# A change to a kernel

A Trainium2 kernel in raw Bass. Each change is traced through the code before it is run; then its result is given, and at the end why.

## The inputs

From the reference program:

~~~python
kernel_name = 'mk_xattn_seq_d2_seqx_r4_e066d5'
~~~

The reference program's inputs, by name, type and shape:

~~~text
x: float32 [8, 256, 512]
ctx_2048: float32 [8, 256, 512]
mask_1x1xSxS2_fc1: float32 [1, 1, 256, 256]
mask_Bx1xSxS2_ff1: float32 [8, 1, 256, 256]
mask_Bx1xSxS2_ff0: float32 [8, 1, 256, 256]
L0_xattn_ln1_s: float32 [512]
L0_xattn_ln1_b: float32 [512]
L0_xattn_w_qkv: float32 [512, 1536]
L0_xattn_b_qkv: float32 [1536]
L0_xattn_w_ao: float32 [512, 512]
L0_xattn_b_ao: float32 [512]
L0_xattn_ln2_s: float32 [512]
L0_xattn_ln2_b: float32 [512]
L0_xattn_w_q: float32 [512, 512]
L0_xattn_b_q: float32 [512]
L0_xattn_w_kv: float32 [512, 1024]
L0_xattn_b_kv: float32 [1024]
L0_xattn_w_co: float32 [512, 512]
L0_xattn_b_co: float32 [512]
L0_xattn_ln3_s: float32 [512]
L0_xattn_ln3_b: float32 [512]
L0_xattn_w1: float32 [512, 2048]
L0_xattn_b1: float32 [2048]
L0_xattn_w2: float32 [2048, 512]
L0_xattn_b2: float32 [512]
L1_xattn_Wq: float32 [512, 512]
L1_xattn_bq: float32 [512]
L1_xattn_Wk: float32 [512, 128]
L1_xattn_bk: float32 [128]
L1_xattn_Wv: float32 [512, 128]
L1_xattn_bv: float32 [128]
L1_xattn_Wo: float32 [512, 512]
L1_xattn_bo: float32 [512]
L1_xattn_gamma: float32 [512]
L1_xattn_beta: float32 [512]
~~~

## The kernel

This version passes the check below. Parts that the changes do not touch are left out, as marked.

~~~python
from collections import namedtuple
from contextlib import ExitStack, contextmanager
import concourse.bass as bass
import numpy as np
from concourse import mybir
F32 = mybir.dt.float32
F32R = mybir.dt.float32r
ALU = mybir.AluOpType
ACT = mybir.ActivationFunctionType
P = 128
BATCHES, TOKENS, D = 8, 256, 512
TOK = TOKENS // P
KT = D // P
# ... lines 14 to 19 stand in the diff
GELU_C, GELU_A = 0.7978845608028654, 0.044715
def at(batch, per, extra=0):
    r, k = batch
    return r * (2 * per) + (k * per + extra)
def wait(eng, sem, value):
    if not isinstance(value, int) or value > 0:
        eng.wait_ge(sem, value)
def passed(eng, sem, value, count):
    wait(eng, sem, value)
    if not isinstance(value, int):
        eng.sem_inc(count, 1)
def nxt(batch):
    return batch[0], batch[1] + 1
def prv(batch):
    return batch[0], batch[1] - 1
# ... lines 35 to 45 left out
def passes(nc, out, stationary, moving, first, last):
    (sh, sl), (mh, ml) = stationary, moving
    nc.tensor.matmul(out, sh, mh, start=first, stop=False)
    nc.tensor.matmul(out, sh, ml, start=False, stop=False)
    return nc.tensor.matmul(out, sl, mh, start=False, stop=last)
def chunks_of(w, high, low, rows, at_col, scale=None):
    n = w.shape[1]
    for k in range(rows // P):
        for c in range(0, n, 512):
# ... lines 55 to 73 stand in the diff
    return vector.rearrange("(a n) -> a n", a=1).broadcast_to([P, n])
def attention_stage(nc, ctx, name, shared, out, *, q_src, weights, biases, norm, mask, mask_kind,
                    enc, heads, kv_heads, first_stage=False):
    x, mean, rstd, stats, ident, banks = (shared[n] for n in ("x", "mean", "rstd", "stats", "ident", "banks"))
# ... lines 78 to 108 stand in the diff
    prob = sb("prob", [P, PROBS, TOK, TOKENS])
    ring = prob[:, :, :, :].rearrange("p s t n -> p s (t n)")
# ... lines 111 to 166 stand in the diff
    block = ctx.enter_context(nc.Block())
# ... lines 168 to 175 stand in the diff
            for b in range(BATCHES):
                sp.dma_start(x[:, TOK * b:TOK * (b + 1), :],
# ... lines 178 to 184 stand in the diff
            src = rows[n] if isinstance(n, int) else rows[bass.ds(n, 1)].rearrange("a p d -> (a p) d")
            sp.dma_start(enc_in[:, :], src).then_inc(s.enc_loaded, 16)
        def load_mask(b):
            n = at(b, 1)
            src = mask[0:1] if mask_kind == "shared" else mask[bass.ds(n, 1)] if not isinstance(n, int) else mask[n:n + 1]
# ... lines 190 to 221 stand in the diff
                load_enc(p, 1)
            for u in order:
                stack(u, p)
        over_batches(sp, step)
    @block.gpsimd
    def _(pool):
        if first_stage:
            nc.gpsimd.memset(ident[:, :], 0.0).then_inc(shared["ident_in"], 1)
            pool.wait_ge(shared["ident_in"], 1)
# ... lines 231 to 246 stand in the diff
            buf = p[1] % mask_bufs
            pool.wait_ge(s.mask_loaded, at(p, 16, 16) if mask_kind != "shared" else 16)
            pool.sem_inc(s.pool_passed, 1)
            a, c = (1.0, -10000.0) if multiply else (0.0, -1.0)
            nc.gpsimd.tensor_scalar(offset[:, buf, :, :], masks[:, buf, :, :], a, c, ALU.subtract,
                                    ALU.mult).then_inc(s.offset_in, 1)
        def bias_x(b):
            wait(pool, s.normed, at(b, TOK, TOK))
            for t in range(TOK):
                tile = x[:, bass.ds(at(b, TOK, t), 1), :] if not isinstance(at(b, 1), int) else x[:, at(b, TOK, t):at(b, TOK, t) + 1, :]
                nc.gpsimd.tensor_tensor(tile, tile, o_bias[:, :].rearrange("p (a d) -> p a d", a=1),
# ... lines 258 to 285 stand in the diff
        act.wait_ge(s.neg_bias, 1)
        def high(j, p):
            u = uses[j]
            bank = proj_bank[j % 2]
            act.wait_ge(s.proj_done, at(p, NP, j + 1))
            if u[0] in ("turn_x", "turn_enc"):
# ... lines 292 to 311 stand in the diff
        def evacuate(u, b):
            act.wait_ge(s.turned, at(b, NU, u + 1))
            if u % QUAD < 2:
# ... lines 315 to 362 stand in the diff
                    src = xn[:, t, :]
                else:
                    pe.wait_ge(s.enc_loaded, at(p, 16 * TOK, 16 * (t + 1)))
# ... lines 366 to 399 stand in the diff
            wait(pe, s.pt_odd if u % 2 else s.pt_even, at(b, NU // 2, u // 2))
            for kt in range(TOK):
                for t in range(TOK):
                    c = kt * TOKENS + t * P
                    ins = nc.tensor.transpose(pt_bank[u % 2][:, c:c + P], prob[:, u % PROBS, t, kt * P:(kt + 1) * P], ident[:, :])
            ins.then_inc(s.turned, 1)
        def times_values(q, b):
            g = q // QPG
            pe.wait_ge(s.pt_even, at(b, NU // 2, 2 * (q + 1)))
            pe.wait_ge(s.pt_odd, at(b, NU // 2, 2 * (q + 1)))
# ... lines 410 to 415 left out
            for kt in range(TOK):
                for i in range(QUAD):
                    u = q * QUAD + i
                    h = head_of(u)
                    if small:
                        c = HD * (1 - q % 2)
                        v = value[:, b[1] % 2, kt, h // REP, c:c + 2 * HD]
                    else:
                        v = value[:, b[1] % 2, kt, h * HD:(h + 1) * HD]
# ... lines 425 to 462 stand in the diff
        if norm:
            if first_stage:
                for i in range(TILES):
                    if i % TOK == 0:
                        dve.wait_ge(s.x_in, 16 * BATCHES)
# ... lines 468 to 479 stand in the diff
        def tile_of(arr, n):
            return arr[:, n:n + 1] if isinstance(n, int) else arr[:, bass.ds(n, 1)]
        def normalise(t, p):
            wait(dve, s.proj_done, at(prv(p), NP, index[("turn_x", 1)] + 1))
            n = at(p, TOK, t)
            src = x[:, n:n + 1, :] if isinstance(n, int) else x[:, bass.ds(n, 1), :]
# ... lines 486 to 488 left out
            else:
                ins = nc.vector.tensor_copy(dst, src)
            ins.then_inc(s.normed, 1)
        def low(j, p):
            u = uses[j]
            bank = proj_bank[j % 2]
# ... lines 495 to 504 stand in the diff
                return
            dve.wait_ge(s.high_done, at(p, NH, highs.index(u) + 1))
            if u[0] in ("turn_x", "turn_enc"):
                c = slice(u[1] * P, (u[1] + 1) * P)
# ... lines 509 to 517 stand in the diff
            ins.then_inc(s.proj_free, 1)
        def add_out(t, b):
            dve.wait_ge(s.out_done, at(b, TOK, t + 1))
# ... lines 521 to 527 stand in the diff
            n = at(b, TOK, t)
            tile = x[:, n, :] if isinstance(n, int) else x[:, bass.ds(n, 1), :]
            st = stats[:, n, :] if isinstance(n, int) else stats[:, bass.ds(n, 1), :]
            nc.vector.bn_stats(st, tile).then_inc(s.stats_done, 1)
# ... lines 532 to 597 stand in the diff
    done = shared["moments_done"]
    for i in range(TILES):
        nc.vector.bn_aggr(moments[:, i, :], stats[:, i, :]).then_inc(done, 1)
    shared["n_moments"] += TILES
    nc.vector.wait_ge(done, shared["n_moments"])
    nc.vector.tensor_copy(mean[:, :], moments[:, :, 0])
    return nc.vector.tensor_scalar(rstd[:, :], moments[:, :, 1], eps, None, ALU.add)
def mlp_stage(nc, ctx, shared, w1, b1, w2, b2, norm):
    x, mean, rstd, stats, ident, banks = (shared[n] for n in ("x", "mean", "rstd", "stats", "ident", "banks"))
    F = w1.shape[1]
    FT = F // P
    PAIRS = FT // 2
    HELD = 4
    def sb(n, shape, dt=F32):
        return ctx.enter_context(nc.sbuf_tensor(f"mlp_{n}", shape, dt))
# ... lines 613 to 615 left out
    xt_hi, xt_lo = sb("xt_hi", [P, KT, TOKENS], F32R), sb("xt_lo", [P, KT, TOKENS], F32R)
    ring = sb("ring", [P, STAGED, 2 * TOKENS])
# ... lines 618 to 621 left out
    hid_bank, out_bank, turn_bank = banks[0:4], [banks[4], banks[7]], banks[5:7]
# ... lines 623 to 627 left out
    chunks = (list(chunks_of(w1, w1_hi, w1_lo, D, 0)) + list(chunks_of(w2, w2_hi, w2_lo, F, 0, 0.5)))
# ... lines 629 to 638 left out
        for dst, src in ((b1_col[:, :], b1.rearrange("(j p) -> p j", p=P)), (b2_row[:, :], row_of(b2, D)),
                         (n_scale[:, :], row_of(norm[0], D)), (n_bias[:, :], row_of(norm[1], D))):
# ... lines 641 to 767 left out
        def normalise(t, p):
            wait(dve, s.turned, at(p, 2))
            n = at(p, TOK, t)
            src = x[:, n:n + 1, :] if isinstance(n, int) else x[:, bass.ds(n, 1), :]
            nc.vector.tensor_scalar(xn[:, t:t + 1, :], src, tile_of(mean, n), tile_of(rstd, n), ALU.subtract,
                                    ALU.mult).then_inc(s.normed, 1)
# ... lines 774 to 801 left out
    scale = ctx.enter_context(nc.sbuf_tensor("last_scale", [P, D], F32))
    bias = ctx.enter_context(nc.sbuf_tensor("last_bias", [P, D], F32))
# ... lines 804 to 841 left out
        before = set(nc.free_semaphores)
# ... lines 843 to 854 left out
def build(nc, a, out):
    with ExitStack() as ctx:
        shared = {"x_dram": a["x"]}
        for n, shape in (("x", [P, TILES, D]), ("mean", [P, TILES]), ("rstd", [P, TILES]),
                         ("stats", [P, TILES, 6]), ("moments", [P, TILES, 2]), ("ident", [P, P])):
            shared[n] = ctx.enter_context(nc.sbuf_tensor(n, shape, F32))
        shared["banks"] = [ctx.enter_context(nc.psum_tensor(f"bank{i}", [P, 512], F32)) for i in range(8)]
        shared["ident_in"] = ctx.enter_context(nc.semaphore("ident_in"))
        shared["moments_done"] = ctx.enter_context(nc.semaphore("moments_done"))
# ... lines 864 to 866 left out
        qkv, bqkv, kv, bkv = L0["w_qkv"], L0["b_qkv"], L0["w_kv"], L0["b_kv"]
# ... lines 868 to 896 left out
    for name, value in inputs.items():
# ... lines 898 to 904 left out
~~~

## The check

Each version is built for the chip and then run in the instruction-level simulator with its race detector on. The run must end, and the outputs must be finite and agree with the reference within bounds. A version can fail by a data race, a semaphore race, a deadlock, NaN or inf, wrong values, a read of memory that it has not written, or a refusal by the build. The simulator fills memory that was never written with NaN and refuses most reads of bytes that still belong to an earlier tile.

## Change 1, to the kernel above

~~~diff
--- before.py
+++ after.py
@@ -14,6 +14,7 @@
 TILES = BATCHES * TOK
 GROUPS = D // P
 QUAD = 4
+ROWS = 32
 PROBS = 4
 STAGED = 4
 BIG = 3.0e38
@@ -55,19 +56,22 @@
             m = min(512, n - c)
             yield (w[k * P:(k + 1) * P, c:c + m], high[:, k, at_col + c:at_col + c + m],
                    low[:, k, at_col + c:at_col + c + m], scale)
-def load_chunks(sp, chunks, ring, s):
-    for n, (src, _, _, _) in enumerate(chunks):
+def load_chunks(sp, chunks, ring, s, start=0, end=None):
+    for n, (src, _, _, _) in list(enumerate(chunks))[start:end]:
         wait(sp, s.w_split, n - STAGED + 1)
         sp.dma_start(ring[:, n % STAGED, 0:src.shape[1]], src).then_inc(s.w_in[n % STAGED], 16)
-def high_chunks(nc, act, chunks, ring, s):
-    for n, (src, high, _, scale) in enumerate(chunks):
+def landed(ring, n, shape):
+    chunk = ring[:, n % STAGED, 0:int(np.prod(shape[1:]))]
+    return chunk if len(shape) == 2 else chunk.rearrange("p (g c) -> p g c", g=shape[1])
+def high_chunks(nc, act, chunks, ring, s, start=0, end=None):
+    for n, (src, high, _, scale) in list(enumerate(chunks))[start:end]:
         act.wait_ge(s.w_in[n % STAGED], 16 * (n // STAGED + 1))
-        nc.scalar.activation(high, ring[:, n % STAGED, 0:src.shape[1]], ACT.Copy,
+        nc.scalar.activation(high, landed(ring, n, high.shape), ACT.Copy,
                              scale=1.0 if scale is None else scale).then_inc(s.w_high, 1)
-def low_chunks(nc, dve, chunks, ring, s):
-    for n, (src, high, low, scale) in enumerate(chunks):
+def low_chunks(nc, dve, chunks, ring, s, start=0, end=None):
+    for n, (src, high, low, scale) in list(enumerate(chunks))[start:end]:
         dve.wait_ge(s.w_high, n + 1)
-        nc.vector.scalar_tensor_tensor(out=low, in0=ring[:, n % STAGED, 0:src.shape[1]],
+        nc.vector.scalar_tensor_tensor(out=low, in0=landed(ring, n, high.shape),
                                        scalar=1.0 if scale is None else scale, in1=high.bitcast(F32),
                                        op0=ALU.mult, op1=ALU.subtract).then_inc(s.w_split, 1)
 def row_of(vector, n):
@@ -78,31 +82,32 @@
     HD = D // heads
     KVD = kv_heads * HD
     REP = heads // kv_heads
-    K = 3 * HD
+    K = 3 * ROWS
     NU = heads
     NQ = NU // QUAD
     PER_GROUP = P // HD
+    CLASSES = P // ROWS
+    HALF = NU // 2
     QPG = PER_GROUP // QUAD
     QS = -1.0 / float(np.sqrt(HD))
     multiply = mask_kind != "added"
     mask_bufs = 1 if mask_kind == "shared" else 2
     small = HD < 32
     LAG = 3
+    TAIL = LAG + 3
     def sb(n, shape, dt=F32):
         return ctx.enter_context(nc.sbuf_tensor(f"{name}_{n}", shape, dt))
     q_w, k_w, v_w, o_w = weights
     q_b, k_b, v_b, o_b = biases
-    KB = KVD // P
-    cols = {"q": 0, "k": D, "v": D + KVD, "o": D + 2 * KVD}
-    NC = 2 * D + 2 * KVD
+    cols = {"q": 0, "k": D, "o": 2 * D, "v": 3 * D}
+    NC = 3 * D + KVD
     w_hi, w_lo = sb("w_hi", [P, KT, NC], F32R), sb("w_lo", [P, KT, NC], F32R)
     xn = sb("xn", [P, TOK, D])
     enc_in = sb("enc_in", [P, D]) if enc is not None else None
     xt_hi, xt_lo = sb("xt_hi", [P, KT, TOKENS], F32R), sb("xt_lo", [P, KT, TOKENS], F32R)
-    part_hi, part_lo = sb("part_hi", [P, 2, 2, TOKENS], F32R), sb("part_lo", [P, 2, 2, TOKENS], F32R)
-    q_stack = sb("q_stack", [K, heads, TOKENS], F32R)
-    k_bufs = 2 if small else 1
-    k_stack = sb("k_stack", [K, k_bufs, kv_heads, TOKENS], F32R)
+    part_slots = 4 if small else 2
+    part_hi, part_lo = (sb(n, [P, part_slots, 2, TOKENS], F32R) for n in ("part_hi", "part_lo"))
+    q_stack, k_stack = (sb(n, [K, D // ROWS, TOKENS], F32R) for n in ("q_stack", "k_stack"))
     value = sb("value", [P, 2, TOK, kv_heads, 3 * HD]) if small else sb("value", [P, 2, TOK, D])
     masks = sb("masks", [P, mask_bufs, TOK, TOKENS])
     offset = sb("offset", [P, mask_bufs, TOK, TOKENS]) if multiply else masks
@@ -111,56 +116,87 @@
     neg_max, sums, inv = (sb(n, [P, PROBS, TOK]) for n in ("neg_max", "sums", "inv"))
     prob_t = sb("prob_t", [P, 2 * QUAD, TOK, TOKENS])
     ctx_hi, ctx_lo = sb("ctx_hi", [P, GROUPS, TOKENS], F32R), sb("ctx_lo", [P, GROUPS, TOKENS], F32R)
-    q_bias, k_bias = sb("q_bias", [P, GROUPS]), sb("k_bias", [P, KB])
+    q_bias, k_bias = sb("q_bias", [P, GROUPS]), sb("k_bias", [P, GROUPS])
     v_bias, o_bias = sb("v_bias", [P, KVD]), sb("o_bias", [P, D])
     if norm:
         n_scale, n_bias = sb("n_scale", [P, D]), sb("n_bias", [P, D])
     score_bank, pt_bank = banks[0:2], banks[2:4]
     ctx_bank, proj_bank = [banks[4], banks[7]], banks[5:7]
+    def out_bank(t):
+        return proj_bank[(out_at + t) % 2][:, :]
     w_in = [ctx.enter_context(nc.semaphore(f"{name}_w_in{i}")) for i in range(STAGED)]
     stacked = {}
     s = semaphores(nc, ctx, name, """
         const_in w_high w_split x_in neg_bias value_zero stats_in std_in rstd_in
         normed scaled affine enc_loaded mask_loaded offset_in
-        proj_done high_done proj_free scores_done masked maxed exp_done inv_done prob_done
+        proj_done high_done proj_free scores_done masked k_bias_zero weight_zero maxed exp_done inv_done prob_done
         turned pt_even pt_odd pv_done ctx_high ctx_split out_done x_biased out_added stats_done
         sp_passed pool_passed dve_passed""", w_in=w_in, stacked=stacked)
-    uses = []
-    if enc is not None:
-        uses += [("turn_enc", 0), ("turn_enc", 1)]
+    if small:
+        table = [("turn_x", 0, 3, 3, None), ("turn_x", 1, 4, 4, None), ("q", 0, 6, 7, 0), ("q", 1, 8, 9, 1),
+                 ("turn_enc", 0, 10, 10, None), ("turn_enc", 1, 12, 12, None), ("k", 0, 17, 19, 2),
+                 ("k", 1, 21, 23, 3), ("v", 0, 24, 25, None), ("v", 1, 26, 27, None)]
+        out_slots, out_at, ctx_slots = (12, 13, 14, 15), 6, (17, 20, 28, 36)
+    elif enc is not None:
+        table = [("turn_x", 0, 3, 3, None), ("turn_x", 1, 4, 4, None), ("q", 0, 5, 6, 0), ("q", 1, 7, 8, 1),
+                 ("turn_enc", 0, 9, 9, None), ("turn_enc", 1, 9, 9, None), ("k", 0, 10, 11, 0),
+                 ("k", 1, 14, 15, 0), ("v", 0, 16, 17, None), ("v", 1, 18, 19, None)]
+        out_slots, out_at, ctx_slots = (11, 12, 12, 13), 7, (14, 15, 17, 20)
     else:
-        uses += [("turn_x", 0), ("turn_x", 1)]
-    uses += [("v", 0)] if small else [("v", 0), ("v", 1)]
-    uses += [("k", 0)] if small else [("k", 0), ("k", 1)]
-    if enc is not None:
-        uses += [("turn_x", 0), ("turn_x", 1)]
-    uses += [("q", 0), ("q", 1)]
+        table = [("turn_x", 0, 3, 3, None), ("turn_x", 1, 4, 4, None), ("k", 0, 5, 6, 0), ("q", 0, 7, 8, 1),
+                 ("k", 1, 12, 13, 0), ("q", 1, 14, 15, 1), ("v", 0, 16, 17, None), ("v", 1, 18, 19, None)]
+        out_slots, out_at, ctx_slots = (9, 10, 11, 12), 4, (13, 14, 16, 20)
+    uses = [u[:2] for u in table]
+    halves = [u[2:4] for u in table]
+    part_slot = {u[:2]: u[4] for u in table if u[4] is not None}
     NP = len(uses)
     assert NP % 2 == 0
     index = {u: j for j, u in enumerate(uses)}
     highs = [u for u in uses if u[0] != "v"]
     NH = len(highs)
     parts = [u for u in uses if u[0] in "qk"]
+    order = sorted(parts, key=lambda u: (u[1], index[u]))
     stacked.update({u: ctx.enter_context(nc.semaphore(f"{name}_stacked_{u[0]}{u[1]}")) for u in parts})
-    blocks = {u: min(2, KB) if u[0] == "k" else 2 for u in parts}
-    n_dma = {u: 3 * PER_GROUP for u in parts}
-    gap = (NU - 3) / (NP + 1)
-    slot_of = {j: int(3 + (j + 1) * gap) for j in range(NP)}
-    slot_of[NP - 1] = NU + 1
-    SLOTS = NU + LAG + 3
-    def uses_at(t):
-        return [j for j in range(NP) if slot_of[j] == t]
+    N_DMA = 3 * CLASSES
+    N_CONST = 7 if small else 6 if norm else 4
+    def in_slot(t, slot, b, attend, finish):
+        if slot == t and attend:
+            return [b]
+        if slot == t + NU and finish:
+            return [prv(b)]
+        return []
+    def halves_at(t, b, project, finish):
+        late = [(j, half, b) for j in range(NP) for half in range(2) if halves[j][half] == t + NU and finish]
+        return late + [(j, half, nxt(b)) for j in range(NP) for half in range(2) if halves[j][half] == t and project]
+    def evacuated_at(t, b, project, finish):
+        slots = [halves[j][1] + (0 if "turn" in uses[j][0] else 1) for j in range(NP)]
+        late = [(j, b) for j in range(NP) if slots[j] == t + NU and finish]
+        return late + [(j, nxt(b)) for j in range(NP) if slots[j] == t and project]
+    def unit_at(t, lag, b, attend, finish):
+        if t >= lag:
+            return [(t - lag, b)] if attend else []
+        return [(t - lag + NU, prv(b))] if finish else []
     def head_of(u):
         if not small:
             return u
         g, r = divmod(u, PER_GROUP)
         return g * PER_GROUP + 2 * (r % QUAD) + r // QUAD
-    def units_before(u):
-        kind, pair = u
-        return 0 if kind == "k" and small else (pair + 1) * 2 * PER_GROUP
-    chunks = []
-    for key, w, sc in (("v", v_w, None), ("k", k_w, None), ("q", q_w, QS), ("o", o_w, None)):
-        chunks += list(chunks_of(w, w_hi, w_lo, D, cols[key], sc))
+    key_order = list(dict.fromkeys(u[0] for u in uses if u[0] in "qkv")) + ["o"]
+    w_of = {"q": q_w, "k": k_w, "v": v_w, "o": o_w}
+    chunks, chunk_end, chunk_start = [], {}, {}
+    for key in key_order:
+        chunk_start[key] = len(chunks)
+        if small and key == "k":
+            for k in range(KT):
+                views = [part[:, k, D:2 * D].rearrange("p (g c) -> p g c", g=kv_heads) for part in (w_hi, w_lo)]
+                for c in (0, 3 * HD):
+                    chunks.append((k_w[k * P:(k + 1) * P, :], views[0][:, :, c:c + HD], views[1][:, :, c:c + HD], None))
+        else:
+            chunks += list(chunks_of(w_of[key], w_hi, w_lo, D, cols[key], QS if key == "q" else None))
+        chunk_end[key] = len(chunks)
+    split_before = {0: [key_order[0]]}
+    for key, nxt_key in zip(key_order, key_order[1:]):
+        split_before.setdefault(index[(key, 0)], []).append(nxt_key)
     def w_part(key, k, a, b):
         c = cols[key]
         return w_hi[:, k, c + a:c + b], w_lo[:, k, c + a:c + b]
@@ -168,8 +204,15 @@
     @block.sync
     def _(sp):
         small_in = [(q_bias[:, :], q_b.rearrange("(j p) -> p j", p=P)),
-                    (k_bias[:, :], k_b.rearrange("(j p) -> p j", p=P)),
                     (v_bias[:, :], row_of(v_b, KVD)), (o_bias[:, :], row_of(o_b, D))]
+        if small:
+            sp.wait_ge(s.k_bias_zero, 1)
+            for half in range(2):
+                for c in (0, 3 * HD):
+                    small_in.append((k_bias[64 * half + c:64 * half + c + HD, :],
+                                     k_b.rearrange("(j g d) -> g d j", g=2, d=HD)[half]))
+        else:
+            small_in.append((k_bias[:, :], k_b.rearrange("(j p) -> p j", p=P)))
         if norm:
             small_in += [(n_scale[:, :], row_of(norm[0], D)), (n_bias[:, :], row_of(norm[1], D))]
         if first_stage:
@@ -178,7 +221,6 @@
                              shared["x_dram"][b].rearrange("(t p) d -> p t d", p=P)).then_inc(s.x_in, 16)
         for dst, src in small_in:
             sp.dma_start(dst, src, allow_slow_non_contiguous=True).then_inc(s.const_in, 16)
-        load_chunks(sp, chunks, ring, s)
         def load_enc(b, t):
             rows = enc.rearrange("b (t p) d -> (b t) p d", p=P)
             n = at(b, TOK, t)
@@ -190,32 +232,37 @@
             sp.dma_start(masks[:, b[1] % mask_bufs, :, :],
                          src.rearrange("a b (t p) n -> p (a b t) n", p=P)).then_inc(s.mask_loaded, 16)
         def stack(u, p):
-            j, slot = index[u], parts.index(u) % 2
-            passed(sp, s.proj_free, at(p, NP, j + 1), s.sp_passed)
-            before = units_before(u)
-            passed(sp, s.scores_done, at(prv(p), NU, before), s.sp_passed)
-            for r in range(PER_GROUP):
+            passed(sp, s.proj_free, at(p, NP, index[u] + 1), s.sp_passed)
+            passed(sp, s.scores_done, at(prv(p), NU, (u[1] + 1) * HALF), s.sp_passed)
+            stack_of = q_stack if u[0] == "q" else k_stack
+            for r in range(CLASSES):
                 for part in range(3):
                     low = part == (1 if u[0] == "q" else 2)
-                    src = (part_lo if low else part_hi)[r * HD:(r + 1) * HD, slot, 0:blocks[u], :]
-                    if u[0] == "q" or not small:
-                        dst = q_stack if u[0] == "q" else k_stack[:, 0]
-                        h = 2 * PER_GROUP * u[1] + r
-                        dst = dst[part * HD:(part + 1) * HD, h:h + PER_GROUP * (blocks[u] - 1) + 1:PER_GROUP, :]
-                    else:
-                        dst = k_stack[part * HD:(part + 1) * HD, p[1] % 2, r:r + 1, :]
+                    src = (part_lo if low else part_hi)[r * ROWS:(r + 1) * ROWS, part_slot[u], :, :]
+                    g = 2 * CLASSES * u[1] + r
+                    dst = stack_of[part * ROWS:(part + 1) * ROWS, g:g + CLASSES + 1:CLASSES, :]
                     sp.dma_start(dst.bitcast(F32), src.bitcast(F32)).then_inc(s.stacked[u], 16)
         def step(b, attend, project, finish):
             if not project:
                 return
             p = nxt(b)
-            order = parts if small else [("k", 0), ("q", 0), ("k", 1), ("q", 1)]
+            if not attend:
+                load_mask(p)
+                if enc is not None:
+                    load_enc(p, 0)
+                load_chunks(sp, chunks, ring, s, 0, chunk_end[key_order[1]])
+                if enc is not None:
+                    sp.wait_ge(s.proj_done, index[("turn_enc", 0)] + 1)
+                    load_enc(p, 1)
+                load_chunks(sp, chunks, ring, s, chunk_end[key_order[1]], None)
+                for u in order:
+                    stack(u, p)
+                return
             if enc is not None:
                 passed(sp, s.proj_done, at(prv(p), NP, index[("turn_enc", 1)] + 1), s.sp_passed)
                 load_enc(p, 0)
-            if mask_kind != "shared" or not attend:
-                if attend:
-                    passed(sp, s.maxed, at(b, NU, 0), s.sp_passed)
+            if mask_kind != "shared":
+                passed(sp, s.maxed, at(b, NU, 0), s.sp_passed)
                 load_mask(p)
             if enc is not None:
                 passed(sp, s.proj_done, at(p, NP, index[("turn_enc", 0)] + 1), s.sp_passed)
@@ -231,16 +278,18 @@
             nc.gpsimd.affine_select(out=ident[:, :], in_=ident[:, :], compare_op=ALU.not_equal, fill=1.0,
                                     base=0, pattern=[[-1, P]], channel_multiplier=1).then_inc(shared["ident_in"], 1)
         if small:
+            nc.gpsimd.memset(k_bias[:, :], 0.0).then_inc(s.k_bias_zero, 1)
+            nc.gpsimd.memset(w_hi[:, :, D:2 * D].bitcast(F32), 0.0).then_inc(s.weight_zero, 1)
+            nc.gpsimd.memset(w_lo[:, :, D:2 * D].bitcast(F32), 0.0).then_inc(s.weight_zero, 1)
             nc.gpsimd.memset(value[:, :, :, :, :], 0.0).then_inc(s.value_zero, 1)
-        pool.wait_ge(s.const_in, 16 * (6 if norm else 4))
+        pool.wait_ge(s.const_in, 16 * N_CONST)
         nc.gpsimd.tensor_scalar(q_bias[:, :], q_bias[:, :], QS, None, ALU.mult).then_inc(s.neg_bias, 1)
-        def affine(p):
-            if not norm:
-                return
-            for t in range(TOK):
+        def affine(p, i):
+            t = i // 2
+            if i % 2 == 0:
                 pool.wait_ge(s.normed, at(p, TOK, t + 1))
                 nc.gpsimd.tensor_tensor(xn[:, t, :], xn[:, t, :], n_scale[:, :], ALU.mult).then_inc(s.scaled, 1)
-            for t in range(TOK):
+            else:
                 pool.wait_ge(s.scaled, at(p, TOK, t + 1))
                 nc.gpsimd.tensor_tensor(xn[:, t, :], xn[:, t, :], n_bias[:, :], ALU.add).then_inc(s.affine, 1)
         def offsets(p):
@@ -258,28 +307,29 @@
                                         ALU.add).then_inc(s.x_biased, 1)
         def step(b, attend, project, finish):
             p = nxt(b)
-            if not attend:
-                if project:
-                    offsets(p)
-                    affine(p)
-                return
-            for t in range(SLOTS):
-                if 1 <= t <= NU:
-                    u = t - 1
-                    pool.wait_ge(s.inv_done, at(b, NU, u + 1))
+            if not attend and project:
+                if norm:
+                    for i in range(2 * TOK):
+                        affine(p, i)
+                offsets(p)
+            for t in range(NU if attend else 1):
+                for u, ub in unit_at(t, 1, b, attend, finish):
+                    pool.wait_ge(s.inv_done, at(ub, NU, u + 1))
                     pr = prob[:, u % PROBS, :, :]
                     nc.gpsimd.tensor_tensor(pr, pr, inv[:, u % PROBS, :].rearrange("p (t a) -> p t a", a=1)
                                             .broadcast_to([P, TOK, TOKENS]), ALU.mult).then_inc(s.prob_done, 1)
-                if t == 1 and project:
-                    affine(p)
-                if t == 4 and project and mask_kind != "shared":
+                if norm and attend and project and t < 2 * TOK:
+                    affine(p, t)
+                if t == 5 and project and mask_kind != "shared":
                     offsets(p)
-                if t == 6:
+                if t == 8:
                     bias_x(b)
         over_batches(pool, step)
     @block.scalar
     def _(act):
-        high_chunks(nc, act, chunks, ring, s)
+        if small:
+            act.wait_ge(s.weight_zero, 2)
+        high_chunks(nc, act, chunks, ring, s, 0, chunk_end[key_order[0]])
         if norm:
             act.wait_ge(s.stats_in, 1)
             nc.scalar.activation(rstd[:, :], rstd[:, :], ACT.Sqrt).then_inc(s.std_in, 1)
@@ -292,20 +342,12 @@
                 nc.scalar.activation(xt_hi[:, :, u[1] * P:(u[1] + 1) * P], bank[:, :].rearrange("p (k t) -> p k t", k=KT),
                                      ACT.Copy).then_inc(s.high_done, 1)
                 return
-            i = parts.index(u)
-            slot = i % 2
-            if i >= 2:
-                v = parts[i - 2]
-                wait(act, s.stacked[v], at(p, 16 * n_dma[v], 16 * n_dma[v]))
-            else:
-                v = parts[len(parts) - 2 + i] if len(parts) % 2 == 0 else None
-                if v is None:
-                    for v in parts:
-                        wait(act, s.stacked[v], at(prv(p), 16 * n_dma[v], 16 * n_dma[v]))
-                else:
-                    wait(act, s.stacked[v], at(prv(p), 16 * n_dma[v], 16 * n_dma[v]))
+            slot = part_slot[u]
+            same = [v for v in parts if part_slot[v] == slot]
+            v = same[same.index(u) - 1]
+            wait(act, s.stacked[v], at(p if index[v] < index[u] else prv(p), 16 * N_DMA, 16 * N_DMA))
             bias = q_bias if u[0] == "q" else k_bias
-            for m in range(blocks[u]):
+            for m in range(2):
                 ins = nc.scalar.activation(part_hi[:, slot, m, :], bank[:, m * TOKENS:(m + 1) * TOKENS], ACT.Identity,
                                            bias=bias[:, 2 * u[1] + m:2 * u[1] + m + 1])
             ins.then_inc(s.high_done, 1)
@@ -315,48 +357,52 @@
                 wait(act, s.pv_done, at(b, NQ, u // QUAD - 1))
             nc.scalar.activation(prob_t[:, u % (2 * QUAD), :, :].rearrange("p t n -> p (t n)"), pt_bank[u % 2][:, :],
                                  ACT.Copy).then_inc(s.pt_odd if u % 2 else s.pt_even, 1)
+        def exponentials(u, b):
+            act.wait_ge(s.maxed, at(b, NU, u + 1))
+            for h in range(TOK):
+                pr = prob[:, u % PROBS, h, :]
+                ins = nc.scalar.activation(pr, pr, ACT.Exp, bias=neg_max[:, u % PROBS, h:h + 1], scale=-1.0,
+                                           accum_out=sums[:, u % PROBS, h:h + 1])
+            ins.then_inc(s.exp_done, 1)
+        def context_high(g, b):
+            act.wait_ge(s.pv_done, at(b, NQ, (g + 1) * QPG))
+            wait(act, s.out_done, at(b, TOK))
+            nc.scalar.activation(ctx_hi[:, g, :], ctx_bank[g % 2][:, 0:TOKENS], ACT.Copy).then_inc(s.ctx_high, 1)
         def step(b, attend, project, finish):
-            p = nxt(b)
-            if not attend:
-                if project:
-                    for j in range(NP):
-                        if uses[j] in highs:
-                            high(j, p)
+            if not attend and project:
+                for j in range(NP):
+                    for key in split_before.get(j, [])[1 if j == 0 else 0:]:
+                        high_chunks(nc, act, chunks, ring, s, chunk_start[key], chunk_end[key])
+                    if uses[j] in highs:
+                        high(j, nxt(b))
                 return
-            for t in range(SLOTS + 1):
-                if project:
-                    for j in uses_at(t - 1):
-                        if uses[j] in highs:
-                            high(j, p)
-                u = t - LAG
-                if 0 <= u < NU and (not small or u % 2 == 0):
-                    evacuate(u, b)
-                if t < NU:
-                    act.wait_ge(s.maxed, at(b, NU, t + 1))
-                    for h in range(TOK):
-                        pr = prob[:, t % PROBS, h, :]
-                        ins = nc.scalar.activation(pr, pr, ACT.Exp, bias=neg_max[:, t % PROBS, h:h + 1], scale=-1.0,
-                                                   accum_out=sums[:, t % PROBS, h:h + 1])
-                    ins.then_inc(s.exp_done, 1)
-                q = (t - 8) // QUAD if t >= 8 and (t - 8) % QUAD == 0 else None
-                if q is not None and q < NQ and (q + 1) % QPG == 0:
-                    g = q // QPG
-                    act.wait_ge(s.pv_done, at(b, NQ, q + 1))
-                    wait(act, s.out_done, at(b, TOK))
-                    nc.scalar.activation(ctx_hi[:, g, :], ctx_bank[g % 2][:, 0:TOKENS], ACT.Copy).then_inc(s.ctx_high, 1)
+            for t in range(NU if attend else TAIL):
+                for u, ub in unit_at(t, LAG, b, attend, finish):
+                    if not small or u % 2 == 0:
+                        evacuate(u, ub)
+                if attend:
+                    exponentials(t, b)
+                for j, p in evacuated_at(t, b, project, finish and attend):
+                    if uses[j] in highs:
+                        high(j, p)
+                for g in range(GROUPS):
+                    for gb in in_slot(t, ctx_slots[g], b, attend, finish):
+                        context_high(g, gb)
         over_batches(act, step)
     @block.tensor
     def _(pe):
-        pe.wait_ge(s.w_split, len(chunks))
         if first_stage:
             pe.wait_ge(shared["ident_in"], 2)
-        def project_use(j, p):
+        def project_use(j, half, p):
             u = uses[j]
             bank = proj_bank[j % 2]
-            wait(pe, s.proj_free, at(p, NP, j - 1))
-            if j < 2:
-                wait(pe, s.out_added, at(prv(p), TOK, j + 1 - TOK))
+            if half == 0:
+                wait(pe, s.proj_free, at(p, NP, j - 1))
+                if out_at <= j < out_at + TOK:
+                    wait(pe, s.out_added, at(prv(prv(p)), TOK, j - out_at + 1))
             if u[0] in ("turn_x", "turn_enc"):
+                if half == 1:
+                    return
                 t = u[1]
                 if u[0] == "turn_x":
                     pe.wait_ge(s.affine if norm else s.normed, at(p, TOK, t + 1))
@@ -366,34 +412,36 @@
                     src = enc_in[:, :]
                 for k in range(KT):
                     ins = nc.tensor.transpose(bank[:, k * P:(k + 1) * P], src[:, k * P:(k + 1) * P], ident[:, :])
-            elif u[0] == "v":
-                pe.wait_ge(s.proj_free, at(p, NP, j if small or u[1] == 0 else j - 1))
-                for t in (range(TOK) if small else [u[1]]):
-                    for k in range(KT):
-                        rows = xt_hi[:, k, t * P:(t + 1) * P], xt_lo[:, k, t * P:(t + 1) * P]
-                        c = t * KVD if small else 0
-                        ins = passes(nc, bank[:, c:c + KVD], rows, w_part("v", k, 0, KVD), k == 0, k == KT - 1)
+                ins.then_inc(s.proj_done, 1)
+                return
+            if half == 0:
+                turned = index[("turn_enc" if enc is not None and u[0] in "kv" else "turn_x", 1)]
+                pe.wait_ge(s.proj_free, at(p, NP, turned + 1))
+                if isinstance(p[0], int) and p == (0, 0):
+                    pe.wait_ge(s.w_split, chunk_end[u[0]])
+            if u[0] == "v":
+                for k in range(half * KT // 2, (half + 1) * KT // 2):
+                    rows = xt_hi[:, k, u[1] * P:(u[1] + 1) * P], xt_lo[:, k, u[1] * P:(u[1] + 1) * P]
+                    ins = passes(nc, bank[:, 0:KVD], rows, w_part("v", k, 0, KVD), k == 0, k == KT - 1)
             else:
-                if u[0] == "q" and u[1] == 0:
-                    pe.wait_ge(s.proj_free, at(p, NP, index[("turn_x", 1)] + 1))
-                for m in range(blocks[u]):
-                    c = (2 * u[1] + m) * P
-                    for k in range(KT):
-                        ins = passes(nc, bank[:, m * TOKENS:(m + 1) * TOKENS], w_part(u[0], k, c, c + P),
-                                     (xt_hi[:, k, :], xt_lo[:, k, :]), k == 0, k == KT - 1)
-            ins.then_inc(s.proj_done, 1)
+                c = (2 * u[1] + half) * P
+                for k in range(KT):
+                    ins = passes(nc, bank[:, half * TOKENS:(half + 1) * TOKENS], w_part(u[0], k, c, c + P),
+                                 (xt_hi[:, k, :], xt_lo[:, k, :]), k == 0, k == KT - 1)
+            if half == 1:
+                ins.then_inc(s.proj_done, 1)
         def scores(u, b):
             h = head_of(u)
             wait(pe, s.masked if multiply else s.maxed, at(b, NU, u - 1))
-            if u % (2 * PER_GROUP) == 0:
-                pair = u // (2 * PER_GROUP)
-                v = ("q", pair)
-                pe.wait_ge(s.stacked[v], at(b, 16 * n_dma[v], 16 * n_dma[v]))
-                v = ("k", 0 if small else pair)
-                pe.wait_ge(s.stacked[v], at(b, 16 * n_dma[v], 16 * n_dma[v]))
+            if u % HALF == 0:
+                for key in "qk":
+                    pe.wait_ge(s.stacked[(key, u // HALF)], at(b, 16 * N_DMA, 16 * N_DMA))
+            q_group = h * HD // ROWS
+            k_group = h // REP * 2 + h % 2 if small else h
             for t in range(TOK):
-                ins = nc.tensor.matmul(score_bank[u % 2][:, t * TOKENS:(t + 1) * TOKENS], q_stack[:, h, t * P:(t + 1) * P],
-                                       k_stack[:, b[1] % k_bufs, h // REP, :], start=True, stop=True)
+                ins = nc.tensor.matmul(score_bank[u % 2][:, t * TOKENS:(t + 1) * TOKENS],
+                                       q_stack[:, q_group, t * P:(t + 1) * P], k_stack[:, k_group, :],
+                                       start=True, stop=True)
             ins.then_inc(s.scores_done, 1)
         def turn(u, b):
             pe.wait_ge(s.prob_done, at(b, NU, u + 1))
@@ -425,38 +473,44 @@
                     ins = nc.tensor.matmul(ctx_bank[g % 2][32 * i:32 * i + 32, 0:TOKENS], v, prob_t[:, u % (2 * QUAD), kt, :],
                                            start=first and kt == 0, stop=last and kt == TOK - 1)
             ins.then_inc(s.pv_done, 1)
-        def project_out(t, b, last_projected, projected_between):
-            if t == 0:
-                pe.wait_ge(s.ctx_split, at(b, GROUPS, GROUPS))
-            wait(pe, s.proj_free, at(last_projected, NP, NP + t - 1))
-            if not projected_between:
-                wait(pe, s.out_added, at(b, TOK, t + 1 - TOK))
-            for k in range(KT):
+        def project_out(t, half, b, p, projecting):
+            if half == 0:
+                if t == 0:
+                    pe.wait_ge(s.ctx_split, at(b, GROUPS, GROUPS))
+                    if not projecting:
+                        pe.wait_ge(s.proj_free, NP * BATCHES)
+                if projecting:
+                    pe.wait_ge(s.proj_free, at(p, NP, out_at - 1 + t))
+                else:
+                    wait(pe, s.out_added, at(b, TOK, t + 1 - TOK))
+            for k in range(half * KT // 2, (half + 1) * KT // 2):
                 rows = ctx_hi[:, k, t * P:(t + 1) * P], ctx_lo[:, k, t * P:(t + 1) * P]
-                ins = passes(nc, proj_bank[t][:, :], rows, w_part("o", k, 0, D), k == 0, k == KT - 1)
-            ins.then_inc(s.out_done, 1)
+                ins = passes(nc, out_bank(t), rows, w_part("o", k, 0, D), k == 0, k == KT - 1)
+            if half == 1:
+                ins.then_inc(s.out_done, 1)
         def step(b, attend, project, finish):
-            p = nxt(b)
+            if not attend and project:
+                for j in range(NP):
+                    for half in range(2):
+                        project_use(j, half, nxt(b))
+                pe.wait_ge(s.w_split, len(chunks))
+                return
+            for t in range(NU if attend else TAIL):
+                if attend:
+                    scores(t, b)
+                for u, ub in unit_at(t, LAG, b, attend, finish):
+                    turn(u, ub)
+                for q in range(NQ):
+                    for qb in in_slot(t, LAG + QUAD * (q + 1), b, attend, finish):
+                        times_values(q, qb)
+                for i, slot in enumerate(out_slots):
+                    if slot == t and finish and attend:
+                        project_out(i // 2, i % 2, prv(b), nxt(b), project)
+                for j, half, p in halves_at(t, b, project, finish and attend):
+                    project_use(j, half, p)
             if not attend:
-                if project:
-                    for j in range(NP):
-                        project_use(j, p)
-                if finish:
-                    for t in range(TOK):
-                        project_out(t, prv(b), prv(b), False)
-                return
-            for t in range(SLOTS):
-                if t < NU:
-                    scores(t, b)
-                if 0 <= t - LAG < NU:
-                    turn(t - LAG, b)
-                if t >= 7 and (t - 7) % QUAD == 0 and (t - 7) // QUAD < NQ:
-                    times_values((t - 7) // QUAD, b)
-                if finish and t in (1, 2):
-                    project_out(t - 1, prv(b), b, True)
-                if project:
-                    for j in uses_at(t):
-                        project_use(j, p)
+                for i in range(2 * TOK):
+                    project_out(i // 2, i % 2, prv(b), None, False)
         over_batches(pe, step)
     @block.vector
     def _(dve):
@@ -468,12 +522,12 @@
                     nc.vector.bn_stats(stats[:, i, :], x[:, i, :]).then_inc(s.stats_done, 1)
                 dve.wait_ge(s.stats_done, TILES)
             aggregate(nc, shared, 1e-5).then_inc(s.stats_in, 1)
-        low_chunks(nc, dve, chunks, ring, s)
+        low_chunks(nc, dve, chunks, ring, s, 0, chunk_end[key_order[0]])
         if norm:
             dve.wait_ge(s.std_in, 1)
             nc.vector.reciprocal(rstd[:, :], rstd[:, :]).then_inc(s.rstd_in, 1)
             dve.wait_ge(s.rstd_in, 1)
-        dve.wait_ge(s.const_in, 16 * (6 if norm else 4))
+        dve.wait_ge(s.const_in, 16 * N_CONST)
         dve.wait_ge(s.neg_bias, 1)
         if small:
             dve.wait_ge(s.value_zero, 1)
@@ -495,10 +549,9 @@
             if u[0] == "v":
                 dve.wait_ge(s.proj_done, at(p, NP, j + 1))
                 if small:
-                    for t in range(TOK):
-                        ins = nc.vector.tensor_tensor(value[:, p[1] % 2, t, :, HD:2 * HD],
-                                                      bank[:, t * KVD:(t + 1) * KVD].rearrange("p (h d) -> p h d", d=HD),
-                                                      v_bias[:, :].rearrange("p (h d) -> p h d", d=HD), ALU.add)
+                    ins = nc.vector.tensor_tensor(value[:, p[1] % 2, u[1], :, HD:2 * HD],
+                                                  bank[:, 0:KVD].rearrange("p (h d) -> p h d", d=HD),
+                                                  v_bias[:, :].rearrange("p (h d) -> p h d", d=HD), ALU.add)
                 else:
                     ins = nc.vector.tensor_tensor(value[:, p[1] % 2, u[1], :], bank[:, :], v_bias[:, :], ALU.add)
                 ins.then_inc(s.proj_free, 1)
@@ -509,9 +562,9 @@
                 nc.vector.tensor_tensor(xt_lo[:, :, c], bank[:, :].rearrange("p (k t) -> p k t", k=KT),
                                         xt_hi[:, :, c].bitcast(F32), ALU.subtract).then_inc(s.proj_free, 1)
                 return
-            slot = parts.index(u) % 2
+            slot = part_slot[u]
             bias = q_bias if u[0] == "q" else k_bias
-            for m in range(blocks[u]):
+            for m in range(2):
                 ins = nc.vector.scalar_tensor_tensor(out=part_lo[:, slot, m, :], in0=bank[:, m * TOKENS:(m + 1) * TOKENS],
                                                      scalar=bias[:, 2 * u[1] + m:2 * u[1] + m + 1],
                                                      in1=part_hi[:, slot, m, :].bitcast(F32), op0=ALU.add, op1=ALU.subtract)
@@ -521,7 +574,7 @@
             dve.wait_ge(s.x_biased, at(b, TOK, t + 1))
             n = at(b, TOK, t)
             tile = x[:, n:n + 1, :] if isinstance(n, int) else x[:, bass.ds(n, 1), :]
-            nc.vector.tensor_tensor(tile, proj_bank[t][:, :].rearrange("p (a d) -> p a d", a=1), tile,
+            nc.vector.tensor_tensor(tile, out_bank(t).rearrange("p (a d) -> p a d", a=1), tile,
                                     ALU.add).then_inc(s.out_added, 1)
         def take_stats(t, b):
             dve.wait_ge(s.out_added, at(b, TOK, t + 1))
@@ -532,66 +585,71 @@
         def reciprocals(u, b):
             dve.wait_ge(s.exp_done, at(b, NU, u + 1))
             nc.vector.reciprocal(inv[:, u % PROBS, :], sums[:, u % PROBS, :]).then_inc(s.inv_done, 1)
+        def mask_and_max(t, b):
+            buf = b[1] % mask_bufs
+            if multiply:
+                dve.wait_ge(s.masked, at(b, NU, t + 1))
+            dve.sem_inc(s.dve_passed, 1)
+            for h in range(TOK):
+                src = prob[:, t % PROBS, h, :] if multiply else score_bank[t % 2][:, h * TOKENS:(h + 1) * TOKENS]
+                ins = nc.vector.tensor_tensor_reduce(out=prob[:, t % PROBS, h, :], in0=src, in1=offset[:, buf, h, :],
+                                                     scale=1.0, scalar=BIG, op0=ALU.add, op1=ALU.min,
+                                                     accum_out=neg_max[:, t % PROBS, h:h + 1])
+            ins.then_inc(s.maxed, 1)
+        def evacuate(u, b):
+            dve.wait_ge(s.turned, at(b, NU, u + 1))
+            if u % QUAD < 2:
+                wait(dve, s.pv_done, at(b, NQ, u // QUAD - 1))
+            nc.vector.tensor_copy(prob_t[:, u % (2 * QUAD), :, :].rearrange("p t n -> p (t n)"),
+                                  pt_bank[1][:, :]).then_inc(s.pt_odd, 1)
+        def context_low(g, b):
+            dve.wait_ge(s.ctx_high, at(b, GROUPS, g + 1))
+            nc.vector.tensor_tensor(ctx_lo[:, g, :], ctx_bank[g % 2][:, 0:TOKENS], ctx_hi[:, g, :].bitcast(F32),
+                                    ALU.subtract).then_inc(s.ctx_split, 1)
         def step(b, attend, project, finish):
-            p = nxt(b)
-            if not attend:
-                if project:
-                    for t in range(TOK):
-                        normalise(t, p)
-                    for j in range(NP):
-                        low(j, p)
-                if finish:
-                    for t in range(TOK):
-                        add_out(t, prv(b))
-                    for t in range(TOK):
-                        take_stats(t, prv(b))
+            if not attend and project:
+                for t in range(TOK):
+                    normalise(t, nxt(b))
+                for j in range(NP):
+                    for key in split_before.get(j, [])[1 if j == 0 else 0:]:
+                        low_chunks(nc, dve, chunks, ring, s, chunk_start[key], chunk_end[key])
+                    low(j, nxt(b))
                 return
-            for t in range(SLOTS + 1):
-                buf = b[1] % mask_bufs
-                if t < NU:
+            for t in range(NU if attend else TAIL):
+                if attend:
                     dve.wait_ge(s.scores_done, at(b, NU, t + 1))
                     wait(dve, s.turned, at(b, NU, t + 1 - PROBS))
                     if t == 0:
                         dve.wait_ge(s.offset_in, 1 if mask_kind == "shared" else at(b, 1, 1))
                     if multiply:
                         nc.vector.tensor_tensor(prob[:, t % PROBS, :, :].rearrange("p t n -> p (t n)"), score_bank[t % 2][:, :],
-                                                masks[:, buf, :, :].rearrange("p t n -> p (t n)"), ALU.mult).then_inc(s.masked, 1)
-                if multiply and 1 <= t <= NU:
-                    reciprocals(t - 1, b)
-                if t < NU:
-                    if multiply:
-                        dve.wait_ge(s.masked, at(b, NU, t + 1))
-                    dve.sem_inc(s.dve_passed, 1)
-                    for h in range(TOK):
-                        src = prob[:, t % PROBS, h, :] if multiply else score_bank[t % 2][:, h * TOKENS:(h + 1) * TOKENS]
-                        ins = nc.vector.tensor_tensor_reduce(out=prob[:, t % PROBS, h, :], in0=src, in1=offset[:, buf, h, :],
-                                                             scale=1.0, scalar=BIG, op0=ALU.add, op1=ALU.min,
-                                                             accum_out=neg_max[:, t % PROBS, h:h + 1])
-                    ins.then_inc(s.maxed, 1)
-                if not multiply and 1 <= t <= NU:
-                    reciprocals(t - 1, b)
-                u = t - LAG
-                if small and 0 <= u < NU and u % 2 == 1:
-                    dve.wait_ge(s.turned, at(b, NU, u + 1))
-                    if u % QUAD < 2:
-                        wait(dve, s.pv_done, at(b, NQ, u // QUAD - 1))
-                    nc.vector.tensor_copy(prob_t[:, u % (2 * QUAD), :, :].rearrange("p t n -> p (t n)"),
-                                          pt_bank[1][:, :]).then_inc(s.pt_odd, 1)
-                if project and t < TOK:
-                    normalise(t, p)
-                if finish and t in (2, 3):
-                    add_out(t - 2, prv(b))
-                if finish and t in (3, 4):
-                    take_stats(t - 3, prv(b))
-                if project:
-                    for j in uses_at(t - 1):
-                        low(j, p)
-                q = (t - 8) // QUAD if t >= 8 and (t - 8) % QUAD == 0 else None
-                if q is not None and q < NQ and (q + 1) % QPG == 0:
-                    g = q // QPG
-                    dve.wait_ge(s.ctx_high, at(b, GROUPS, g + 1))
-                    nc.vector.tensor_tensor(ctx_lo[:, g, :], ctx_bank[g % 2][:, 0:TOKENS], ctx_hi[:, g, :].bitcast(F32),
-                                            ALU.subtract).then_inc(s.ctx_split, 1)
+                                                masks[:, b[1] % mask_bufs, :, :].rearrange("p t n -> p (t n)"),
+                                                ALU.mult).then_inc(s.masked, 1)
+                for u, ub in unit_at(t, 1, b, attend, finish):
+                    reciprocals(u, ub)
+                if attend:
+                    mask_and_max(t, b)
+                for u, ub in unit_at(t, LAG, b, attend, finish):
+                    if small and u % 2 == 1:
+                        evacuate(u, ub)
+                if project and attend and t < TOK:
+                    normalise(t, nxt(b))
+                if finish and attend:
+                    for i in range(TOK):
+                        if t == out_slots[2 * i + 1] + 1:
+                            add_out(i, prv(b))
+                        if t == out_slots[2 * i + 1] + 2:
+                            take_stats(i, prv(b))
+                for j, p in evacuated_at(t, b, project, finish and attend):
+                    low(j, p)
+                for g in range(GROUPS):
+                    for gb in in_slot(t, ctx_slots[g], b, attend, finish):
+                        context_low(g, gb)
+            if not attend:
+                for t in range(TOK):
+                    add_out(t, prv(b))
+                for t in range(TOK):
+                    take_stats(t, prv(b))
         over_batches(dve, step)
 def aggregate(nc, shared, eps):
     stats, moments, mean, rstd = (shared[n] for n in ("stats", "moments", "mean", "rstd"))
~~~

### Trace

1. Hunks in diff order.
 - ROWS = 32. `load_chunks`, `high_chunks` and `low_chunks` take a range, and `landed` reshapes a ring slot.
 - K = 96. `w_hi`/`w_lo` are re-columned (NC = 3D+KVD), parts get 4 or 2 slots, and q_stack and k_stack become [96,16,256].
 - k_bias is widened; semaphores k_bias_zero and weight_zero are new. `table` gives each projection two half slots and a part slot; out_slots, out_at and ctx_slots are new.
 - SP: k_bias pieces, new stack shapes, loads interleaved in the prologue.
 - Pool: memsets, affine spread over t = 0..3, bias_x at t = 8.
 - Act, PE and DVE: work past slot NU moves into the next step, and the output projection uses `proj_bank[(out_at + t) % 2]`.

2. Shapes. `PER_GROUP // QUAD` must be at least 1, so HD ≤ 32: a non-small stage has HD = 32 and NU = 16. For small, 16 k groups at two per kv head give HD = 16, NU = 32 and 8 kv heads.

3. Do the small k weights line up? The views put each kv head in 64 columns, at c = 0..15 and 48..63, over zeros. Group 2g holds data in rows 0–15 and group 2g+1 in rows 16–31. `k_group = h // REP * 2 + h % 2` picks the half matching head h in q group h//2. k_bias follows at 64*half+c. Act's writes follow the memsets through `act.wait_ge(s.weight_zero, 2)`.

4. Space. For small, w grows 2 × 6144 B and the parts 2 × 4096 B, while q_stack shrinks by 16384 B: net +4096 B per partition. Formed from the visible tensors, that stage is at most about 204.6 kB against about 213 kB usable. Non-small sizes stay the same to within bytes.

5. Is N_CONST right? Small lists 3 + 4 = 7 DMAs without norm, and 9 with. Whether the small stage has a norm is in left-out lines; nothing is concluded.

6. Can the prologue lock? Self table: key order k, q, v, o. Act splits q before high(k0), v before high(q0), and o before v0. SP loads o chunks 12..15 needing `w_split` 9..12, reached by j = 3, so SP gets to `stack` before act's high(k1) needs stacked k0. Enc with HD = 32: v is split before high(k0), so w_split = 12 is again reached before the wait on stacked q0. No cycle in either.

7. Are stacks overwritten early? `stack` waits scores_done at `(u[1] + 1) * HALF` of the previous batch; pair 0 covers groups 0..7, exactly what units 0..HALF−1 read. Part slots are guarded by the stacked wait on the previous user of the slot. Closed.

8. Output projection in the projection banks, self table, out_at = 4. Out 0 uses bank 5 (`proj_bank[0]`) after proj_free 3, so k0 is evacuated; out 1 uses the other after proj_free 4. k1 (j = 4) then waits out_added for out 0, and q1 for out 1. These waits assume the proj_free count names uses in order. Is that count really in use order? It is incremented only by DVE `low`, so DVE's order must be taken.

9. DVE order across the step boundary, self table, NP = 8. `evacuated_at` computes the slot as `halves[j][1] + (0 if "turn" in uses[j][0] else 1)`.
 - v0: 17+1 = 18, so t = 2 of the next step.
 - v1: 19+1 = 20, so t = 4.
 - turn_x0: 3+0 = 3, so t = 3.
 - turn_x1: 4.
 In step b with finish, attend and project true (b = 1 onward, after a step 0 whose late work the prologue already did), DVE runs low(v0, b) at t = 2, low(turn_x0, b+1) at t = 3, then low(v1, b) at t = 4. The next batch's first use is evacuated before the current batch's last. `late + ...` orders only within one t, so it does not repair this.

10. What PE sees. It issues v0 at t = 0,1, v1 at t = 2,3, then turn_x0 at t = 3 and turn_x1 at t = 4. v1 is j = 7 and writes `proj_bank[1]`; turn_x1 is j = 1 and writes `proj_bank[1]` as well.
 - Before v0's evacuation proj_free is 8b+6. low(v0) makes it 8b+7, low(turn_x0) makes it 8b+8.
 - turn_x0 waits at(p, 8, −1) = 8b+7: v0 is out of bank 0, correct.
 - turn_x1 waits `at(p, NP, j - 1)` = 8(b+1)+0 = 8b+8, meant to mean that v1 is evacuated. It is met by low(turn_x0) while v1 is still in the bank.

11. Does another line order turn_x1's transposes after DVE's read of v1?
 - The out_added wait applies only to j = 4, 5.
 - `s.affine`/`s.normed` comes from pool t = 3 or DVE t = 1.
 - scores(4) ahead of it waits for maxed or masked at unit count 3, done by DVE t = 2.
 - turn(1) waits prob_done 2 and pt counts of earlier units.
 In the other direction, low(v1) waits proj_done 8b+8, which v1's matmul gives. DVE at t = 4 first waits scores_done 5, from PE's scores(4), which precedes turn_x1. Neither side waits on the other.

12. Is the clash practical? DVE must run reciprocals(3) and mask_and_max(4), after scores(4), before reaching low(v1). PE needs only turn(1) and the met waits before its four transposes into `proj_bank[1]`. So the transposes can land before or during the `tensor_tensor` reading `bank[:, :]` into `value`. The Trainium skill says that a TensorE write and a VectorE access to one bank and quadrant at the same time is a PSUM collision, and that engines are ordered only by semaphores.

13. The enc table with HD = 32 has the same v slots (16..19) and turn_x0 at 3, so the same inversion. The small table ends at slot 27 < 32; v1 is evacuated at 28 of the same step, in order.

14. Remaining places. ctx_hi is rewritten only after `out_done` of the previous batch; ctx_slots 13 follows out slot 12. The late value writes go to the other `b[1] % 2` buffer from the one times_values reads at t = 3. Tail: units finish at t ≤ 2, pv at 3, context at 4, all below TAIL = 6. xt_hi is rewritten only after proj_done counts past v1, and PE's matmuls complete in order. These hold.

15. Weighing. No deadlock or refusal shows in the printed lines. The one certain hole is the proj_free count: from step 1 of the self-attention stage, PE's turn_x1 and DVE's read of v1 share `proj_bank[1]` with no order between them. Wrong values could follow, but the race detector should report the unordered PSUM access first. The forecast is a data race.

Verdict before the run: it fails with a data race (chance of passing: 7 in 100).

### Result

The version failed with a data race.

~~~text
PsumBankConflict: PSUM bank conflict (core 0): DVE READ(bank6) and the earlier PE WRITE(bank6) both use PSUM bank 6, partitions 0-31, and nothing orders them: the earlier instruction is PE instruction #410 and engine DVE is only synchronized with PE instructions through #402.
Prior Instruction I-1885 :  PE Matmult out=[dt.float32@bank6_set+384:[[512, 128], [1, 128]]] in=[dt.float32@ident_set:[[128, 128], [1, 128]], dt.float32@self_xn_set+896:[[1024, 128], [1, 128]]] start_tensor_calc=True stop_tensor_calc=True is_transpose=True tile_size=(128, 128) tile_position=(0, 0)  update:S[self_proj_done]++1
Current Instruction I-3338 : DVE TensorTensor wait:S[self_proj_done]>=R[DVE_tmp_3335] out=[dt.float32@self_value_set+1536:[[2048, 128], [1, 512]]] in=[dt.float32@bank6_set:[[512, 128], [1, 512]], dt.float32@self_v_bias_set:[[512, 128], [1, 512]]] op=AluOpType.add  update:S[self_proj_free]++1
~~~

## Trying a fix

Steps 9 to 11 found it. `bank6` is `proj_bank[1]`; `self_xn_set+896` is `turn_x1`'s last transpose (#410), and `self_value_set+1536` is v1's write of an odd batch. The repair must evacuate v1 before `turn_x0`; the enc table shares the slip.

~~~diff
--- before.py
+++ after.py
@@ -141,9 +141,9 @@
         table = [("turn_x", 0, 3, 3, None), ("turn_x", 1, 4, 4, None), ("q", 0, 5, 6, 0), ("q", 1, 7, 8, 1),
                  ("turn_enc", 0, 9, 9, None), ("turn_enc", 1, 9, 9, None), ("k", 0, 10, 11, 0),
-                 ("k", 1, 14, 15, 0), ("v", 0, 16, 17, None), ("v", 1, 18, 19, None)]
+                 ("k", 1, 14, 15, 0), ("v", 0, 16, 17, None), ("v", 1, 17, 18, None)]
         out_slots, out_at, ctx_slots = (11, 12, 12, 13), 7, (14, 15, 17, 20)
     else:
         table = [("turn_x", 0, 3, 3, None), ("turn_x", 1, 4, 4, None), ("k", 0, 5, 6, 0), ("q", 0, 7, 8, 1),
-                 ("k", 1, 12, 13, 0), ("q", 1, 14, 15, 1), ("v", 0, 16, 17, None), ("v", 1, 18, 19, None)]
+                 ("k", 1, 12, 13, 0), ("q", 1, 14, 15, 1), ("v", 0, 16, 17, None), ("v", 1, 17, 18, None)]
         out_slots, out_at, ctx_slots = (9, 10, 11, 12), 4, (13, 14, 16, 20)
     uses = [u[:2] for u in table]
~~~

v1 is now evacuated at slot 19, t = 3, and `late` precedes `turn_x0` there, so `proj_free` 8b+8 means v1 again. At t = 1 PE meets v1's wait for 8b+6 earlier; DVE supplies that at t = 0 without needing later PE work, so no cycle appears. No space changes. The main doubt is a fault hidden in the small stage, whose norm and calls are left out. Chance of passing: 80 in 100.

The patched version passed the check.

The check passed, so the bank 6 conflict is gone, though the patched version was not run on a chip. The patch cures the fault by restoring use order. In both tables v1's two halves move one slot earlier, so its first half shares slot 17 with v0's second half. "The repair must evacuate v1 before `turn_x0`" is too strong, since `turn_x1` could wait for a later count.

## Why change 1 failed

The rule comes from the code: a wait for a count of n shows that the first n uses are evacuated only if their increments are the first n to come. Before the change, `SLOTS = NU + LAG + 3` let a step run on past slot NU, and `slot_of[NP - 1] = NU + 1` kept the last use inside it, so no next use could be counted first. A chip would be exposed too: the Trainium skill's PSUM page describes collisions on one bank and quadrant, and an early transpose overwrites v1.

The trace in hindsight. Steps 9 and 10 decided it, and the result bears out the clash that step 12 called practical.

Step 13 extended the inversion to the encoder table. No message reports that table, and whether a stage with HD = 32 uses it is in left-out lines. The patched version changes both tables, so its pass does not test that line alone.

Step 4's total of at most about 204.6 kB counts only the visible tensors, and step 5 left `N_CONST` open. The patched version keeps these sizes and counts, and it built and ran, so both doubts are settled for the check, as are the prologue lock of step 6 and the small k layout of step 3.

To carry over. When software pipelining carries late work into the next step, list the consumer's increments of a shared counter across the step boundary, and confirm they come in the order that the producer's counted waits assume.
